# A change to a kernel

A Trainium2 kernel in raw Bass. Each change is traced through the code before it is run; then its result is given, and at the end why.

## The inputs

From the reference program:

~~~python
kernel_name = 'mk_cond_resid_d4_seqx_r4_557a2e'
~~~

The reference program's inputs, by name, type and shape:

~~~text
x: float32 [8, 256, 256]
itok_B_0_2: int32 [8]
fside_Bx8_0: float32 [8, 8]
condB_sharedgateprob: float32 [8]
itok_B_0_8: int32 [8]
itok_B_0_7: int32 [8]
L0_cond_expert_wi: float32 [4, 256, 1024]
L0_cond_expert_wo: float32 [4, 1024, 256]
L0_cond_share_wi: float32 [3, 256, 1024]
L0_cond_share_wo: float32 [3, 1024, 256]
L0_cond_gate_vecs: float32 [3, 4]
L0_cond_gate_w1: float32 [1024, 256]
L0_cond_gate_w2: float32 [256, 4]
L1_cond_Wg: float32 [8, 256, 1024]
L1_cond_Wu: float32 [8, 256, 1024]
L1_cond_Wd: float32 [8, 1024, 256]
L1_cond_Sg: float32 [256, 1024]
L1_cond_Su: float32 [256, 1024]
L1_cond_Sd: float32 [1024, 256]
L2_cond_W1: float32 [10, 256, 64]
L2_cond_b1: float32 [10, 64]
L2_cond_W2: float32 [10, 64, 256]
L2_cond_b2: float32 [10, 256]
L2_cond_gamma: float32 [10, 256]
L2_cond_beta: float32 [10, 256]
L3_cond_weight: float32 [8, 256, 256]
L3_cond_bias: float32 [8, 256]
~~~

## The kernel

This version passes the check below. Parts that the changes do not touch are left out, as marked.

~~~python
import concourse.bass as bass
from concourse import mybir
from contextlib import ExitStack
B, S, D, F = 8, 256, 256, 1024
P = 128
DT = D // P
FT = F // P
NB = 4
BLK = B * S // NB
NSH = 3
NE1 = 9
A2 = 64
# ... lines 13 to 16 left out
L0_STEPS = NJ * FT
L0_ALL = NB * L0_STEPS
EX_STEPS = 4 * FT
EX_CH = EX_STEPS // 2
SUMS = [0, 1, 0, 1, 0, 1, 0]
PLAIN0 = 4 + 4 * NSH
LAST_JOBS = [(0, BLK), (BLK, BLK), (2 * BLK, BLK), (3 * BLK, S), (3 * BLK + S, S)]
NS = NE1 - 1
PAIRS = FT // 2
NSS = NS * 2 * PAIRS
GU_AT = [0, 1, 3, 4]
D_AT = [2, 2, 5, 5]
L1_CH = 6
SLOT = 18 * 1024
TILES = [(0, 0), (1, 1), (1, 0), (0, 1)]
RING = [0, 1, 2, 0]
STAGES = ["x2a", "x2b", "up", "hid", "down", "res", "square", "scale", "var", "eps", "diag", "rstd",
# ... lines 34 to 43 stand in the diff
    q = (k + 1) // 2
    if k == 0 or (k % 2 == 1) != (q % 4 == 0):
        return None
    if first and q == 5 or last_block and q in (9, EX_CH):
        return None
    return q
def local_step(k):
    return FT * job_of_expert(k // FT) + k % FT
def stream_table():
    sh = lambda j, m, h: ("plain", 1 + 4 * j + 2 * h + m)
    t = [("plain", 0), sh(0, 0, 0), sh(0, 1, 0), sh(0, 0, 1), sh(0, 1, 1),
         sh(1, 0, 0), sh(1, 1, 0), sh(1, 0, 1), ("expert", 0), ("expert", 1), ("expert", 2), ("expert", 3), ("expert", 4), ("expert", 5),
# ... lines 56 to 64 left out
def build(nc, xT_d, sh_d, ex_d, l1_d, types_d, types_row_d, gvec_d, gw1_d, gw2_d, prob_d, sgate_d, w1_d, w2_d, b1_d, cols_d, w3_d, bias_d, ident_d, out_d):
# ... lines 66 to 81 left out
    W = place("weights", [P, 6, 2, FT * D], f32r)
# ... lines 83 to 86 left out
    xh = place("x_hi", [P, DT, B * S], f32r)
    xl = place("x_lo", [P, DT, B * S], f32r)
    acc = place("shared_sums", [P, NSH, DT, BLK], f32)
    gw1 = place("gate_w1", [P, 8, D], f32)
    hid = place("hidden", [P, 2, 2, BLK], f32r)
# ... lines 92 to 126 left out
    dnl = [place(f"last_down{s}", [P, 2, 2, D], f32r, over="weights", skip=(48 + 4 * s) * K1) for s in range(PAIRS)]
    ostage = place("out_stage", [P, 2, 4, D], f32, over="weights", skip=8 * K1)
    w3 = [place(f"l3_w{b}", [P, 2, DT * D], f32r, over="weights", skip=(4 * b if b < 2 else 64 + 4 * (b - 2)) * K1)
          for b in range(B)]
    w2 = [place(f"l2_w2_{b}", [A2, 2, D], f32r, over=where_in, skip=2 * K1 * at)
          for b, (where_in, at) in enumerate([("hidden", 2), ("hidden", 3), ("expert_in", 2), ("expert_in", 3),
                                              ("weights", 46), ("weights", 47), ("expert_out", 2), ("expert_out", 3)])]
    biasb = place("l3_bias", [P, B, D], f32, over="shared_sums")
    diag = place("rstd_diag", [P, 4, P], f32, over="shared_sums", skip=4 * B * D)
    ident = place("ident", [P, P], f32, over="shared_sums", skip=4 * B * D + 16 * P)
    small = 4 * B * D + 20 * P
    cols = place("l2_cols", [P, B, 6], f32, over="shared_sums", skip=small)
    b1 = place("l2_b1", [A2, B], f32, over="shared_sums", skip=small + 192)
    var = place("variance", [P, 4], f32, over="shared_sums", skip=small + 224)
    rstd = place("rstd", [P, 4], f32, over="shared_sums", skip=small + 256)
# ... lines 142 to 151 left out
    with ctx:
        def bank(name, n):
            return ctx.enter_context(nc.psum_tensor(name, [P, n, 512], f32))
        def sem(name):
            return ctx.enter_context(nc.semaphore(name))
        up_ps = bank("up", 4)
        sums = [bank("sum0", 2), bank("sum1", 2)]
        unit_ps = [sums[0], sums[0], sums[0], up_ps[:, 2:4], sums[0]]
        raw_full = [sem(f"raw_full{i}") for i in range(RAW)]
        warm = sem("warm")
        const_full, gw1_full = sem("const_full"), sem("gw1_full")
        idx_full = sem("idx_full")
        consts = sem("consts")
        softp = sem("softp")
        softe = sem("softe")
        w_hi, w_lo = sem("w_hi"), sem("w_lo")
        exin_hi, exin_lo = sem("exin_hi"), sem("exin_lo")
        exout_hi, exout_lo = sem("exout_hi"), sem("exout_lo")
        up_done, down_done = sem("up_done"), sem("down_done")
        hid_hi, hid_lo = sem("hid_hi"), sem("hid_lo")
        sum_taken = sem("sum_taken")
        silu_done, gated_done = sem("silu_done"), sem("gated_done")
        gate_part, gate_up, gate_prod, gate_logits = sem("gate_part"), sem("gate_up"), sem("gate_prod"), sem("gate_logits")
        gate_shift, gate_exp = sem("gate_shift"), sem("gate_exp")
        x_mixed, x_hi, x_lo = sem("x_mixed"), sem("x_hi_done"), sem("x_lo_done")
        chain = sem("dve_chain")
        small_full = sem("small_full")
        x2_done, x2_hi, x2_lo = sem("x2_done"), sem("x2_hi"), sem("x2_lo")
        ident_full, w3_added = sem("ident_full"), sem("w3_added")
        w2_centered, b2_sum, b2_done = sem("w2_centered"), sem("b2_sum"), sem("b2_done")
        l2_up, l2_hid, l2_down = sem("l2_up"), sem("l2_hid"), sem("l2_down")
        var_done = sem("var_done")
        centered, sq_low, sq_high = sem("centered"), sem("sq_low"), sem("sq_high")
# ... lines 185 to 190 stand in the diff
        c_done = [sem("gate_tiles"), sem("up_tiles")]
        sil_done, gat_done, hi_done, lo_done = sem("silu_tiles"), sem("gated_tiles"), sem("tile_hi"), sem("tile_lo")
        w_sum, xt_sum, xt_hi, xt_lo = sem("w_sums"), sem("x_sums"), sem("x_sums_hi"), sem("x_sums_lo")
        out_ready, stored = sem("out_ready"), [sem("stored0"), sem("stored1")]
        def ss_of(e, j, s):
            return (2 * e + j) * PAIRS + s
        def x_block_of(j, i):
            return slice((2 * j + i) * BLK, (2 * j + i + 1) * BLK)
        def gate_ps(tb):
            return sums[0 if isinstance(tb, int) and tb == NB else 1]
        def ex_slot(n):
            return slice(n // 2 % 2 * S, (n // 2 % 2 + 1) * S)
        def last_steps(step, hooks):
            for T in range(40):
                job = T // FT
                step(T, *LAST_JOBS[job])
                for h in hooks.get(T, []):
                    h()
        def placed(stages):
# ... lines 210 to 216 stand in the diff
            return b + 3
# ... lines 218 to 223 stand in the diff
        def raw_fill(key):
            return 16 * (AT[key] // RAW + 1)
        def late_fill(b):
            key = ("plain", PLAIN0 + L1_CH * NE1 + b)
            before = sum(1 for bb in range(b) if raw_slot(("plain", PLAIN0 + L1_CH * NE1 + bb)) == raw_slot(key))
            return raw_fill(key) + 32 * (before + 1)
        SMALL = 5
        late_small = 3 * B
        @block.sync
        def _(sp):
            def chunk_free(key, more=0):
                c = AT[key] - RAW
# ... lines 236 to 265 left out
            for kind, n in STREAM[:EX_CH + PLAIN0]:
# ... lines 267 to 273 left out
                elif n == 0 or n > 4 * NSH:
# ... lines 275 to 290 left out
            sp.wait_ge(a_done[1], 4 * NSS)
            sp.dma_start(ident[:], ident_d).then_inc(ident_full, 16)
            for b in range(B):
# ... lines 294 to 299 left out
                sp.dma_start(cols[:, b], cols_d[langs[b]]).then_inc(small_full, 16)
                sp.dma_start(b1[:, b:b + 1], b1_d[langs[b]]).then_inc(small_full, 16)
                sp.dma_start(biasb[:, b], bias_d[subjs[b]].to_broadcast([P, D])).then_inc(small_full, 16)
            for i in range(len(LAST_JOBS)):
                _, _, t, c, n = unit(i)
                for part in range(2):
                    h = n // 2
                    sp.wait_ge(out_ready, 2 * i + part + 1)
                    sp.dma_start(out_d[t + part * h:t + (part + 1) * h].rearrange("(q p) n -> p q n", p=P),
                                 ostage[:, i % 2, (c + part * h) // P:(c + (part + 1) * h) // P]).then_inc(stored[i % 2], 16)
            sp.wait_ge(stored[0], 96)
            sp.wait_ge(stored[1], 64)
        @block.tensor
        def _(pe):
# ... lines 314 to 356 left out
            def l0_down(tb, n, first):
# ... lines 358 to 371 left out
                if job[0] == "shared":
                    N = BLK
# ... lines 374 to 376 left out
                else:
                    N = S
# ... lines 379 to 409 left out
            def pair_down(k, d):
                e, j, s = k // (2 * PAIRS), k // PAIRS % 2, k % PAIRS
                f, to = TILES[d]
                pe.wait_ge(lo_done, 4 * k + d + 1)
                if j == 0:
                    pe.wait_ge(w_lo, PLAIN0 + L1_CH * e + D_AT[s] + 1)
                if s == 0 and d < 2:
                    pe.wait_ge(sum_taken, NB * NJ + 2 * (2 * e + j) - 1 + to)
                    if k == 0 and to:
                        pe.wait_ge(gate_shift, NB)
                for m in range(DT):
                    c = slice(m * P, (m + 1) * P)
                    last = product(sums[1 - to][:, m, :], dn[s][:, 0, f, c], dn[s][:, 1, f, c], hi[:, d], lo[:, d],
                                   s == 0 and d < 2, s == PAIRS - 1 and d >= 2)
                last.then_inc(d_done, 1)
# ... lines 425 to 430 left out
            def pair_up(e, j, s):
                k = ss_of(e, j, s)
                t0, t1 = x_block_of(j, 0), x_block_of(j, 1)
                r11, r21, r22 = (xh[:, 0, t0], xl[:, 0, t0]), (xh[:, 1, t0], xl[:, 1, t0]), (xh[:, 1, t1], xl[:, 1, t1])
                x1, x2, x3, x4 = ((xt[j][:, 0, i], xt[j][:, 1, i]) for i in range(4))
                A, Bk = (up_ps[:, 0], up_ps[:, 2]), (up_ps[:, 1], up_ps[:, 3])
                def first_products(m):
                    if k == 0:
                        pe.wait_ge(hid_lo, L0_ALL - 3 + 2 * m)
                    else:
                        pe.wait_ge((sil_done, gat_done)[m], 4 * k)
                    block_product(A[m], s, m, 0, r11, True).then_inc(a_done[m], 1)
                    if k == 0:
                        pe.wait_ge(hid_lo, L0_ALL - 2 + 2 * m)
                    else:
                        pe.wait_ge(c_done[m], 3 * k)
                    block_product(Bk[m], s, m, 1, r21, True).then_inc(b_done[m], 1)
                def second_products(m):
                    pe.wait_ge(q_done[m], 3 * k + 1)
                    block_product(A[m], s, m, 4, x2, False).then_inc(a_done[m], 1)
                    pe.wait_ge(c_done[m], 3 * k + 1)
                    block_product(Bk[m], s, m, 5, x3, True).then_inc(b_done[m], 1)
                def third_products(m):
                    pe.wait_ge(q_done[m], 3 * k + 2)
                    block_product(A[m], s, m, 3, x1, False).then_inc(a_done[m], 1)
                    pe.wait_ge(q_done[m], 3 * k + 3)
                    block_product(Bk[m], s, m, 2, x4, False).then_inc(b_done[m], 1)
                def fourth_product(m):
                    pe.wait_ge(c_done[m], 3 * k + 2)
                    block_product(A[m], s, m, 6, r22, False).then_inc(a_done[m], 1)
                def earlier(d):
                    if k:
                        pair_down(k - 1, d)
# ... lines 464 to 482 left out
                earlier(2)
                if fresh:
                    pe.wait_ge(xt_lo, 4 * j + 4)
                third_products(0)
                third_products(1)
                if k == 0:
                    gate_first(NB)
                earlier(3)
                if fresh:
                    pe.wait_ge(x_lo, 2 * j + 2)
                fourth_product(0)
# ... lines 494 to 507 stand in the diff
                        c = slice(b * P, (b + 1) * P)
                        last = product(ps, gul[f // 2][:, 0, m, c], gul[f // 2][:, 1, m, c],
                                       xh[:, dt, tok:tok + N], xl[:, dt, tok:tok + N], dt == 0, dt == DT - 1)
                last.then_inc(up_done, 1)
            def last_down(n, N):
                pe.wait_ge(hid_lo, L0_ALL + n + 1)
                job, f = n // FT, n % FT
                if f == 0:
                    if job:
                        pe.wait_ge(x2_done, DT * job)
                    else:
                        pe.wait_ge(sum_taken, NB * NJ + 4 * NS - 1)
                if n < FT and n % 2 == 0:
                    pe.wait_ge(w_lo, PLAIN0 + L1_CH * NS + D_AT[n // 2] + 1)
                for dt in range(DT):
                    c = slice(dt * P, (dt + 1) * P)
                    last = product(sums[1][:, dt, 0:N], dnl[f // 2][:, 0, f % 2, c], dnl[f // 2][:, 1, f % 2, c],
                                   hi[:, f % 2, 0:N], lo[:, f % 2, 0:N], f == 0, f == FT - 1)
                last.then_inc(down_done, 1)
            def b2_stage():
                pe.wait_ge(small_full, 16 * late_small)
                pe.wait_ge(sum_taken, NB * NJ + 4 * NS)
                pe.matmul(unit_ps[0][:, 1, 0:DT * B], ones[:], cols[:, :, 0:DT], start=True, stop=True).then_inc(b2_sum, 1)
            def l2_up_stage(i):
                b0, nb, t0, c0, n = unit(i)
                pe.wait_ge(w_lo, PLAIN0 + L1_CH * NE1 + b0 + nb)
                if i in (1, 2):
                    pe.wait_ge(out_ready, 2 * i)
                if i == 4:
                    pe.wait_ge(out_ready, 6)
                for b in range(b0, b0 + nb):
                    t, c = slice(b * S, (b + 1) * S), slice(b % 2 * S, (b % 2 + 1) * S)
                    for dt in range(DT):
                        m = slice(dt * A2, (dt + 1) * A2)
                        if b == b0:
                            pe.wait_ge(x2_lo, DT * i + dt + 1)
                        last = product(unit_ps[i][0:A2, 0, c], w1r[:, b, 0, m], w1r[:, b, 1, m],
                                       xh[:, dt, t], xl[:, dt, t], dt == 0, dt == DT - 1)
                last.then_inc(l2_up, 1)
            def l2_down_stage(i):
                b0, nb, t0, c0, n = unit(i)
                if i == 0:
                    pe.wait_ge(b2_done, 1)
                for m in (1, 0):
                    if m == 0:
                        pe.wait_ge(l2_hid, i + 1)
                    for dt in range(DT):
                        for part in (xh, xl):
                            pe.matmul(unit_ps[i][:, m, c0:c0 + n], minus_mean[:], part[:, dt, t0:t0 + n],
                                      start=dt == 0 and part is xh, stop=False, skip_group_check=True)
                for b in range(b0, b0 + nb):
                    c = slice(b % 2 * S, (b % 2 + 1) * S)
                    for m in range(DT):
                        out, k = unit_ps[i][:, m, c], slice(m * P, (m + 1) * P)
                        pe.matmul(out, w2[b][:, 0, k], u[:, 0, c], start=False, stop=False, skip_group_check=True)
                        pe.matmul(out, w2[b][:, 0, k], u[:, 1, c], start=False, stop=False, skip_group_check=True)
                        last = pe.matmul(out, w2[b][:, 1, k], u[:, 0, c], start=False, stop=True, skip_group_check=True)
                last.then_inc(l2_down, 1)
            def var_stage(i):
                b0, nb, t0, c0, n = unit(i)
                pe.wait_ge(sq_low, i + 1)
                pe.wait_ge(sq_high, i + 1)
                for q in range(c0 // P, (c0 + n) // P):
# ... lines 571 to 574 left out
            def rstd_stage(i):
                b0, nb, t0, c0, n = unit(i)
                pe.wait_ge(diag_done, i + 1)
                pe.matmul(unit_ps[i][:, 1, c0:c0 + n], ones[:],
                          diag[:, c0 // P:(c0 + n) // P].rearrange("p q n -> p (q n)"),
                          start=True, stop=True).then_inc(rstd_bc, 1)
            def l3_stage(i, part):
                b0, nb, t0, c0, n = unit(i)
                half = n // P // 2
                for q in range(c0 // P + part * half, c0 // P + (part + 1) * half):
                    b = b0 + (q - c0 // P) // 2
                    t = slice(t0 - c0 + q * P, t0 - c0 + (q + 1) * P)
                    out = unit_ps[i][:, part, q % half * D:(q % half + 1) * D]
                    for dt in range(DT):
                        c = slice(dt * D, (dt + 1) * D)
                        if q == c0 // P:
                            pe.wait_ge(x3_lo, DT * i + dt + 1)
                        pe.matmul(out, xh[:, dt, t], w3[b][:, 0, c], start=dt == 0, stop=False)
# ... lines 593 to 598 stand in the diff
            l0_block(NB - 1)
            for e in range(NS):
                for j in range(2):
# ... lines 602 to 614 stand in the diff
            for T in range(40, 60):
                if T < 42:
                    last_down(T - 2, S)
                for h in hooks.get(T, []):
                    h()
        @block.scalar
        def _(act):
            A = nc.scalar.activation
            def plain_hi(o, dst, more=0, fills=0):
                key = ("plain", o)
                act.wait_ge(raw_full[raw_slot(key)], raw_fill(key) + fills)
                src = raw[:, raw_slot(key)]
                if len(dst.shape) == 3:
                    src = src.rearrange("p (d n) -> p d n", d=DT)
                A(dst, src, ACT.Copy).then_inc(w_hi, 1)
# ... lines 630 to 632 left out
            def x_hi0(o):
                tb = 0 if o == 0 else o - 4 * NSH
                plain_hi(o, xh[:, :, tb * BLK:(tb + 1) * BLK])
            def expert_hi(ring, part, s, q, tb, loop):
# ... lines 637 to 640 left out
                A(ring[:, q % 2, 0], raw[:, raw_slot(key), part * 512:(part + 1) * 512], ACT.Copy).then_inc(s, 1)
            def exout_hook(q, tb, loop):
                if q > 1:
                    act.wait_ge(down_done, L0_STEPS * tb + local_step(2 * q - 3) + 1)
                elif not (isinstance(tb, int) and tb == 0):
                    act.wait_ge(down_done, L0_STEPS * tb)
                expert_hi(exout, 1, exout_hi, q, tb, loop)
            def mixed_hi(tb):
                act.wait_ge(x_mixed, tb)
                p = (tb - 1) * BLK
                sl = slice(p, p + BLK) if isinstance(tb, int) else bass.ds(p, BLK)
                A(xh[:, :, sl], x[:, :, sl], ACT.Copy).then_inc(x_hi, 1)
            def gate_exps(tb):
                act.wait_ge(gate_shift, tb)
                A(gexp[:].rearrange("p b c -> p (b c)"), gexp[:].rearrange("p b c -> p (b c)"), ACT.Exp).then_inc(gate_exp, 1)
            def l0_block(tb, hooks, first=False, last_block=False):
                loop = not isinstance(tb, int)
                for n in range(L0_STEPS):
                    kind, j = L0_JOBS[n // FT]
                    N = BLK if kind == "shared" else S
                    step = L0_STEPS * tb + n
                    act.wait_ge(up_done, step + 1)
                    if kind == "expert" and n % FT >= 2:
                        act.wait_ge(down_done, step - 3)
                    elif not (first and n < 2):
                        act.wait_ge(down_done, step - 1)
                    c = slice(0, BLK) if kind == "shared" else ex_slot(n)
                    A(hid[:, n % 2, 0, c], up_ps[:, n % 4, 0:N], ACT.Relu).then_inc(hid_hi, 1)
                    k = FT * j + n % FT
# ... lines 670 to 682 left out
            A(mhalf[:], mhalf[:], ACT.Copy).then_inc(warm, 1)
            def vec_exp():
                act.wait_ge(softp, 1)
                A(gp[:], gp[:], ACT.Exp, scale=10.0).then_inc(softe, 1)
# ... lines 687 to 700 left out
            def xt_hi_part(j, i):
                act.wait_ge(xt_sum, 4 * j + i + 1)
                A(xt[j][:, 0, i], xs[j][:, i], ACT.Copy).then_inc(xt_hi, 1)
            def raw_pairs(o, lo_b, hi_b):
                return raw[:, raw_slot(("plain", o))].rearrange("p (m n) -> p m n", m=2)[:, :, lo_b * P:hi_b * P]
            def gate_up_hi(e, s):
# ... lines 707 to 710 left out
                A(gu[s][:, 0, :, 3 * P:7 * P], ws[s][:, :, 3 * P:7 * P], ACT.Copy).then_inc(w_hi, 1)
# ... lines 712 to 720 left out
            def last_gate_up_hi(s):
# ... lines 722 to 726 left out
                A(gul[s][:, 0], raw_pairs(o, 0, 4), ACT.Copy).then_inc(w_hi, 1)
# ... lines 728 to 741 left out
            def copied(m, out, ps):
                A(out, ps, ACT.Copy).then_inc(q_done[m], 1)
            def silu(k, i, src):
                A(cg[:, RING[i]], src, ACT.Silu).then_inc(sil_done, 1)
            def tile_hi(k, i):
                act.wait_ge(gat_done, 4 * k + i + 1)
                if k:
                    act.wait_ge(d_done, 4 * (k - 1) + i + 1)
                A(hi[:, i], cu[:, i], ACT.Copy).then_inc(hi_done, 1)
# ... lines 751 to 757 left out
            def pair_tiles(e, j, s):
                k = ss_of(e, j, s)
                act.wait_ge(a_done[0], 4 * k + 1)
                if k:
                    act.wait_ge(gat_done, 4 * k)
# ... lines 763 to 769 left out
                act.wait_ge(c_done[0], 3 * k + 1)
# ... lines 771 to 775 left out
                copied(0, cg[:, 1], up_ps[:, 1])
# ... lines 777 to 779 left out
                copied(1, cu[:, 2], up_ps[:, 2])
                act.wait_ge(b_done[1], 3 * k + 2)
                copied(1, cu[:, 1], up_ps[:, 3])
# ... lines 783 to 785 left out
                act.wait_ge(c_done[0], 3 * k + 2)
                silu(k, 1, cg[:, 1])
                act.wait_ge(c_done[0], 3 * k + 3)
# ... lines 789 to 796 left out
                silu(k, 3, up_ps[:, 0])
# ... lines 798 to 802 left out
            tile_hi(NSS - 1, 3)
            def last_tile(n, N):
                f = n % FT
                act.wait_ge(up_done, L0_ALL + n + 1)
                if n >= 2:
                    act.wait_ge(gated_done, n - 1)
                A(cg[:, f % 2, 0:N], up_ps[:, f % 2, 0:N], ACT.Silu).then_inc(silu_done, 1)
                act.wait_ge(gated_done, n + 1)
                if n >= 2:
                    act.wait_ge(down_done, L0_ALL + n - 1)
                else:
                    act.wait_ge(d_done, 4 * (NSS - 1) + n + 1)
                A(hi[:, f % 2, 0:N], cu[:, f % 2, 0:N], ACT.Copy).then_inc(hid_hi, 1)
            def late_hi(b):
# ... lines 817 to 819 left out
                act.wait_ge(d_done, 4 * NSS)
                A(w3[b][:, 0], raw[:, s, 0:512], ACT.Copy)
                A(w1r[:, b, 0], raw[:, s, 512:640], ACT.Copy)
                act.wait_ge(w2_centered, b + 1)
                A(w2[b][:, 0], raw[0:A2, s, 640:896], ACT.Copy).then_inc(w_hi, 1)
            def unit_hi(ready, done, i, dt):
                b0, nb, t0, c0, n = unit(i)
                act.wait_ge(ready, DT * i + dt + 1)
                A(xh[:, dt, t0:t0 + n], x[:, dt, t0:t0 + n], ACT.Copy).then_inc(done, 1)
            def scale_stage(i):
                b0, nb, t0, c0, n = unit(i)
                act.wait_ge(sq_low, i + 1)
                act.wait_ge(sq_high, i + 1)
                for b in range(b0, b0 + nb):
                    c = slice(b % 2 * S, (b % 2 + 1) * S)
# ... lines 835 to 842 stand in the diff
            hooks[0] = [lambda: last_gate_up_hi(2)]
            hooks[1] = [lambda: last_gate_up_hi(3)]
            hooks[2] = [lambda: last_down_hi(2)]
            last_steps(lambda T, tok, N: last_tile(T, N), hooks)
            for T in range(40, 60):
                for h in hooks.get(T, []):
                    h()
        @block.gpsimd
        def _(pool):
            def lo_part(dst, src, hi):
                return nc.gpsimd.tensor_tensor(dst, src, hi.bitcast(f32), ALU.subtract)
            def expert_lo(q, tb, loop):
# ... lines 855 to 858 left out
            def mixed_lo(tb):
                pool.wait_ge(x_hi, tb)
                p = (tb - 1) * BLK
                sl = slice(p, p + BLK) if isinstance(tb, int) else bass.ds(p, BLK)
                lo_part(xl[:, :, sl], x[:, :, sl], xh[:, :, sl]).then_inc(x_lo, 1)
# ... lines 864 to 875 left out
            def x_sums(j):
                a, b = x_block_of(j, 0), x_block_of(j, 1)
                x1, x2, x3, x4 = (xs[j][:, i] for i in range(4))
                G(x1, x[:, 0, b], x[:, 0, a], ALU.subtract).then_inc(xt_sum, 1)
                pool.wait_ge(xt_sum, 4 * j + 1)
                G(x2, x[:, 1, b], x1, ALU.subtract).then_inc(xt_sum, 1)
                G(x3, x[:, 1, b], x[:, 0, b], ALU.subtract).then_inc(xt_sum, 1)
                pool.wait_ge(xt_sum, 4 * j + 2)
                G(x4, x[:, 1, a], x2, ALU.subtract).then_inc(xt_sum, 1)
# ... lines 885 to 888 left out
            def weight_sums(e, s):
# ... lines 890 to 900 left out
                G(s1, l21, l22, ALU.add).then_inc(w_sum, 1)
                pool.wait_ge(w_sum, base + 1)
                G(s2, s1, l11, ALU.subtract).then_inc(w_sum, 1)
                G(s3, l11, l21, ALU.subtract).then_inc(w_sum, 1)
                pool.wait_ge(w_sum, base + 2)
                G(s4, l12, s2, ALU.subtract).then_inc(w_sum, 1)
# ... lines 907 to 931 left out
            pool.wait_ge(up_done, L0_STEPS * (NB - 1) + FT)
# ... lines 933 to 977 left out
            for i in range(len(LAST_JOBS)):
                b0, nb, t0, c0, n = unit(i)
                q = slice(c0 // P, (c0 + n) // P)
                c = slice(c0, c0 + n)
                pool.wait_ge(centered, DT * i + 1)
                nc.gpsimd.tensor_tensor(sq[:, 0, c], y[:, 0, c], y[:, 0, c], ALU.mult).then_inc(sq_low, 1)
                pool.wait_ge(var_eps, i + 1)
                nc.gpsimd.tensor_tensor(rstd[:, q], var[:, q], mhalf[:, q], ALU.pow).then_inc(rstd_done, 1)
        @block.vector
        def _(dve):
# ... lines 988 to 993 left out
            def plain_lo(o, dst, hi, more=0):
# ... lines 995 to 999 left out
                V.tensor_tensor(dst, src, hi.bitcast(f32), ALU.subtract).then_inc(w_lo, 1)
# ... lines 1001 to 1009 left out
            def constants():
# ... lines 1011 to 1013 left out
                V.tensor_tensor(gp[:], gvec[:], gmax[:].rearrange("p (t o) -> p t o", o=1).to_broadcast([P, 3, 4]),
                                ALU.subtract).then_inc(softp, 1)
# ... lines 1016 to 1037 left out
            def l0_take(tb, jj):
                kind, j = L0_JOBS[jj]
                pair = sums[SUMS[jj]]
                dve.wait_ge(down_done, L0_STEPS * tb + FT * (jj + 1))
# ... lines 1042 to 1051 left out
                if s == 0:
                    V.tensor_scalar(ex, pair[:, :, 0:S], w, None, ALU.mult).then_inc(sum_taken, 1)
                else:
                    V.scalar_tensor_tensor(ex, pair[:, :, 0:S], w, ex, ALU.mult, ALU.add).then_inc(sum_taken, 1)
# ... lines 1056 to 1082 left out
            def gate_shifted(tb):
# ... lines 1084 to 1086 left out
                V.tensor_tensor(gexp[:], lg, glmax[:].rearrange("p (b o) -> p b o", o=1).to_broadcast([P, 2, 4]),
                                ALU.subtract).then_inc(gate_shift, 1)
# ... lines 1089 to 1129 left out
            def l0_block(tb, hooks={}, first=False, last_block=False):
                loop = not isinstance(tb, int)
                for n in range(L0_STEPS):
                    jj = n // FT
                    kind, j = L0_JOBS[jj]
                    N = BLK if kind == "shared" else S
# ... lines 1136 to 1139 left out
                    V.scalar_tensor_tensor(hid[:, n % 2, 1, c], up_ps[:, n % 4, 0:N], 0.0,
                                           hid[:, n % 2, 0, c].bitcast(f32), ALU.max, ALU.subtract).then_inc(hid_lo, 1)
# ... lines 1142 to 1156 left out
            def expert_lo(q, tb, loop):
# ... lines 1158 to 1160 left out
                V.tensor_tensor(exout[:, q % 2, 1], raw[:, s, 512:1024], exout[:, q % 2, 0].bitcast(f32),
                                ALU.subtract).then_inc(exout_lo, 1)
# ... lines 1163 to 1172 left out
            c0 = n_chain[0]
# ... lines 1174 to 1188 left out
            def added(m, i, ps):
                t = (cg[:, RING[i]], cu[:, i])[m]
                V.tensor_tensor(t, ps, t, ALU.add).then_inc(c_done[m], 1)
            def gated_tile(k, i, up):
                dve.wait_ge(sil_done, 4 * k + i + 1)
                V.tensor_tensor(cu[:, i], up, cg[:, RING[i]], ALU.mult).then_inc(gat_done, 1)
            def tile_lo(k, i):
                dve.wait_ge(hi_done, 4 * k + i + 1)
                V.tensor_tensor(lo[:, i], cu[:, i], hi[:, i].bitcast(f32), ALU.subtract).then_inc(lo_done, 1)
            def pair_tiles(e, j, s):
# ... lines 1199 to 1214 left out
                dve.wait_ge(c_done[1], 3 * k + 1)
# ... lines 1216 to 1226 left out
                for m in range(2):
                    dve.wait_ge(a_done[m], 4 * k + 3)
                    dve.wait_ge(q_done[m], 3 * k + 3)
                    added(m, 1, up_ps[:, 2 * m])
                    dve.wait_ge(b_done[m], 3 * k + 3)
                    added(m, 2, up_ps[:, 2 * m + 1])
                dve.wait_ge(c_done[1], 3 * k + 2)
                gated_tile(k, 1, cu[:, 1])
                dve.wait_ge(c_done[1], 3 * k + 3)
# ... lines 1236 to 1241 left out
                gated_tile(k, 3, up_ps[:, 2])
# ... lines 1243 to 1256 left out
            tile_lo(NSS - 1, 2)
            tile_lo(NSS - 1, 3)
            def last_take(job, tok, N):
                e = NE1 - 1
                dve.wait_ge(down_done, L0_ALL + FT * (job + 1))
                for dt in range(DT):
                    for h in range(N // S):
                        xb = x[:, dt, tok + h * S:tok + (h + 1) * S]
                        b = tok // S + h
                        last = V.scalar_tensor_tensor(xb, sums[1][:, dt, h * S:(h + 1) * S],
                                                      coef[:, e, b:b + 1], xb, ALU.mult, ALU.add)
                    last.then_inc(x2_done, 1)
            def last_tile(n, N):
                f = n % FT
                uu = up_ps[:, 2 + f % 2, :] if N == BLK else up_ps[:, f % 2, S:2 * S]
                dve.wait_ge(silu_done, n + 1)
                if n == 0:
                    dve.wait_ge(lo_done, 4 * NSS)
                V.tensor_tensor(cu[:, f % 2, 0:N], uu, cg[:, f % 2, 0:N], ALU.mult).then_inc(gated_done, 1)
# ... lines 1276 to 1286 stand in the diff
                w = raw[0:A2, s, 640:896]
                linked(V.tensor_reduce(w2s[:], w, AX.X, ALU.add))
                V.scalar_tensor_tensor(w, w2s[:].to_broadcast([A2, D]), -1.0 / D, w, ALU.mult,
                                       ALU.add).then_inc(w2_centered, 1)
            def center_b2():
                V.tensor_scalar(minus_mean[:], ones[:], -1.0 / D, None, ALU.mult)
                dve.wait_ge(b2_sum, 1)
                linked(V.tensor_reduce(b2s[:], unit_ps[0][:, 1, 0:DT * B].rearrange("p (b t) -> p b t", t=DT), AX.X, ALU.add))
                V.scalar_tensor_tensor(b2c[:], b2s[:].rearrange("p (b t) -> p b t", t=1).to_broadcast([P, B, DT]),
                                       -1.0 / D, cols[:, :, 0:DT], ALU.mult, ALU.add).then_inc(b2_done, 1)
            def late_lo(b):
                o = PLAIN0 + L1_CH * NE1 + b
# ... lines 1299 to 1301 left out
                V.tensor_tensor(w3[b][:, 1], raw[:, s, 0:512], w3[b][:, 0].bitcast(f32), ALU.subtract)
                V.tensor_tensor(w1r[:, b, 1], raw[:, s, 512:640], w1r[:, b, 0].bitcast(f32), ALU.subtract)
                V.tensor_tensor(w2[b][:, 1], raw[0:A2, s, 640:896], w2[b][:, 0].bitcast(f32),
                                ALU.subtract).then_inc(w_lo, 1)
            def unit_lo(ready, done, i, dt):
                b0, nb, t0, c0, n = unit(i)
                dve.wait_ge(ready, DT * i + dt + 1)
                V.tensor_tensor(xl[:, dt, t0:t0 + n], x[:, dt, t0:t0 + n], xh[:, dt, t0:t0 + n].bitcast(f32),
                                ALU.subtract).then_inc(done, 1)
            def hid_stage(i):
                b0, nb, t0, c0, n = unit(i)
                dve.wait_ge(l2_up, i + 1)
                for b in range(b0, b0 + nb):
                    c = slice(b % 2 * S, (b % 2 + 1) * S)
                    last = V.tensor_scalar(ru[:, c], unit_ps[i][0:A2, 0, c], b1[:, b:b + 1], 0.0, ALU.add, ALU.max)
                linked(last)
                c = slice(c0, c0 + n)
                linked(V.tensor_copy(u[:, 0, c], ru[:, c]))
                V.tensor_tensor(u[:, 1, c], ru[:, c], u[:, 0, c].bitcast(f32), ALU.subtract).then_inc(l2_hid, 1)
            def res_stage(i):
                b0, nb, t0, c0, n = unit(i)
# ... lines 1323 to 1325 left out
                for dt in range(DT):
                    for b in range(b0, b0 + nb):
                        c = slice(b % 2 * S, (b % 2 + 1) * S)
                        last = V.scalar_tensor_tensor(y[:, dt, c], unit_ps[i][:, dt, c], b2c[:, b, dt:dt + 1],
                                                      x[:, dt, b * S:(b + 1) * S], ALU.add, ALU.add)
                    last.then_inc(centered, 1)
            def square_stage(i):
                b0, nb, t0, c0, n = unit(i)
                c = slice(c0, c0 + n)
                dve.wait_ge(centered, DT * (i + 1))
                V.tensor_tensor(sq[:, 1, c], y[:, 1, c], y[:, 1, c], ALU.mult).then_inc(sq_high, 1)
            def eps_stage(i):
                b0, nb, t0, c0, n = unit(i)
                dve.wait_ge(var_done, i + 1)
                qs = slice(c0 // P, (c0 + n) // P)
                V.tensor_scalar(var[:, qs], unit_ps[i][:, 1, qs], 1.0 / D, 1e-5, ALU.mult, ALU.add).then_inc(var_eps, 1)
            def diag_stage(i):
                b0, nb, t0, c0, n = unit(i)
                dve.wait_ge(rstd_done, i + 1)
                for q in range(c0 // P, (c0 + n) // P):
                    last = V.tensor_scalar(diag[:, q], ident[:], rstd[:, q:q + 1], None, ALU.mult)
                last.then_inc(diag_done, 1)
            def norm_stage(i):
                b0, nb, t0, c0, n = unit(i)
                c = slice(c0, c0 + n)
                dve.wait_ge(y_scaled, i + 1)
                dve.wait_ge(rstd_bc, i + 1)
                for dt in range(DT):
                    V.tensor_tensor(y[:, dt, c], unit_ps[i][:, 1, c], y[:, dt, c], ALU.mult).then_inc(normed, 1)
            def add_stage(i):
                b0, nb, t0, c0, n = unit(i)
                for dt in range(DT):
                    dve.wait_ge(normed, DT * i + dt + 1)
                    for b in range(b0, b0 + nb):
                        c = slice(b % 2 * S, (b % 2 + 1) * S)
# ... lines 1361 to 1366 stand in the diff
                q = c0 // P + part * half
                b = b0 + (q - c0 // P) // 2
                dve.wait_ge(l3_done, 2 * i + part + 1)
                if i >= 2 and not part:
                    dve.wait_ge(stored[i % 2], 32 * (i // 2))
                V.tensor_tensor(ostage[:, i % 2, q:q + half],
                                unit_ps[i][:, part, 0:half * D].rearrange("p (q n) -> p q n", q=half),
                                biasb[:, b:b + 1].to_broadcast([P, half, D]), ALU.add).then_inc(out_ready, 1)
            hooks = placed({"x2a": lambda i: unit_lo(x2_hi, x2_lo, i, 0), "x2b": lambda i: unit_lo(x2_hi, x2_lo, i, 1),
# ... lines 1376 to 1382 stand in the diff
            hooks.setdefault(10, []).insert(0, center_b2)
            last_steps(lambda T, tok, N: last_tile(T, N), hooks)
            for T in range(40, 60):
                if T == 42:
                    last_take(4, *LAST_JOBS[4])
                for h in hooks.get(T, []):
                    h()
def kernel(**inputs):
    import numpy as np
    import concourse.bacc as bacc
    from concourse import mybir
    from concourse.bass_utils import run_bass_kernel_spmd
    v = {k: np.asarray(a) for k, a in inputs.items()}
    def by_rows(w):
        n = w.shape[0]
        return w.reshape(n, DT, P, FT, P).transpose(0, 2, 3, 1, 4).reshape(n, P, FT * D)
    def by_hidden(w):
        n = w.shape[0]
        return w.reshape(n, FT, P, D).transpose(0, 2, 1, 3).reshape(n, P, FT * D)
# ... lines 1402 to 1412 left out
    both = np.stack([gates, ups], axis=3).transpose(0, 2, 1, 3, 4, 5).reshape(NE1, PAIRS, P, CH)
    downs = cat("L1_cond_Wd", "L1_cond_Sd").reshape(NE1, 2, 4, P, D).transpose(0, 1, 3, 2, 4).reshape(NE1, 2, P, CH)
    l1 = np.stack([both[:, 0], both[:, 1], downs[:, 0], both[:, 2], both[:, 3], downs[:, 1]], axis=1).reshape(-1, P, CH)
    col = lambda a: a.reshape(-1, DT, P).transpose(0, 2, 1)
    arrays = {
# ... lines 1418 to 1422 left out
        "gw1": v["L0_cond_gate_w1"].reshape(8, P, D).transpose(1, 0, 2),
# ... lines 1424 to 1429 left out
        "cols": np.concatenate([col(v["L2_cond_b2"]), col(v["L2_cond_gamma"]), col(v["L2_cond_beta"])], axis=2),
        "w3": v["L3_cond_weight"].transpose(0, 2, 1).reshape(-1, DT, P, D).transpose(0, 2, 1, 3).reshape(-1, P, DT * D),
# ... lines 1432 to 1438 left out
    out = nc.dram_tensor("out", (B * S, D), mybir.dt.float32, kind="ExternalOutput").ap()
    build(nc, ap["xT"], ap["shared"], ap["experts"], ap["l1"], ap["types"], ap["types_row"], ap["gvec"], ap["gw1"],
          ap["gw2"], ap["prob"], ap["sgate"], ap["w1"], ap["w2"], ap["b1"], ap["cols"], ap["w3"],
# ... lines 1442 to 1444 left out
~~~

## The check

Each version is built for the chip and then run in the instruction-level simulator with its race detector on. The run must end, and the outputs must be finite and agree with the reference within bounds. A version can fail by a data race, a semaphore race, a deadlock, NaN or inf, wrong values, a read of memory that it has not written, or a refusal by the build. The simulator fills memory that was never written with NaN and refuses most reads of bytes that still belong to an earlier tile.

## Change 1, to the kernel above

~~~diff
--- before.py
+++ after.py
@@ -34,10 +34,12 @@
           "norm", "add", "x3a", "x3b", "l3a", "outa", "l3b", "outb"]
 WHEN = [dict(zip(STAGES, at)) for at in (
     (10, 10, 11, 11, 12, 12, 12, 13, 13, 13, 13, 14, 14, 15, 15, 15, 16, 16, 17, 18),
-    (18, 18, 19, 19, 20, 20, 20, 21, 21, 21, 21, 22, 22, 23, 23, 23, 24, 25, 25, 26),
+    (18, 18, 19, 19, 20, 20, 20, 21, 21, 21, 21, 22, 22, 22, 23, 23, 24, 25, 25, 26),
     (26, 27, 28, 28, 30, 30, 30, 31, 32, 32, 32, 34, 34, 35, 36, 36, 37, 37, 38, 38),
-    (34, 34, 35, 36, 37, 37, 38, 38, 40, 40, 43, 44, 45, 48, 49, 49, 50, 52, 53, 56),
-    (42, 42, 43, 44, 45, 46, 47, 49, 48, 49, 51, 52, 53, 54, 55, 55, 56, 56, 57, 57))]
+    (34, 34, 35, 36, 37, 37, 37, 37, 38, 38, 39, 39, 39, 40, 43, 43, 46, 48, 46, 48))]
+WHEN += [{"x2a": 42, "x2b": 42, "up": 43, "hid": 44, "down": 45, "res": 46, "square": 46, "var": 47, "eps": 49,
+          "beta": 40, "part": 44, "split": 47, "scaled": 48, "biased": 49, "final": 50}]
+STAGES += ["beta", "part", "split", "scaled", "biased", "final"]
 def job_of_expert(j):
     return [i for i, (kind, n) in enumerate(L0_JOBS) if kind == "expert" and n == j][0]
 def exout_at(k, first, last_block):
@@ -185,6 +187,8 @@
         var_eps, rstd_done, diag_done, rstd_bc = sem("var_eps"), sem("rstd_done"), sem("diag_done"), sem("rstd_bc")
         y_scaled, normed, x3_done = sem("y_scaled"), sem("normed"), sem("x3_done")
         x3_hi, x3_lo, l3_done = sem("x3_hi"), sem("x3_lo"), sem("l3_done")
+        beta_hi, beta_lo, split_hi, split_lo = sem("beta_hi"), sem("beta_lo"), sem("split_hi"), sem("split_lo")
+        part_done, scaled_done, biased = sem("part_done"), sem("scaled_done"), sem("biased")
         a_done, b_done = [sem("gate_a"), sem("up_a")], [sem("gate_b"), sem("up_b")]
         d_done = sem("down_pair")
         q_done = [sem("gate_copied"), sem("up_copied")]
@@ -210,7 +214,7 @@
             hooks = {}
             for name in STAGES:
                 for u in range(len(WHEN)):
-                    if name in stages:
+                    if name in stages and name in WHEN[u]:
                         hooks.setdefault(WHEN[u][name], []).append((u, STAGES.index(name), stages[name]))
             return {T: [lambda f=f, u=u: f(u) for u, _, f in sorted(v, key=lambda c: c[:2])] for T, v in hooks.items()}
         def late_step(b):
@@ -218,6 +222,9 @@
         def unit(u):
             t, n = LAST_JOBS[u]
             return t // S, n // S, t, t % BLK, n
+        END = len(LAST_JOBS) - 1
+        END_B = B - 1
+        beta_at, split_at = slice(S, S + P), slice(0, S)
         block = ctx.enter_context(nc.Block())
         def raw_slot(key):
             return AT[key] % RAW
@@ -494,14 +501,15 @@
                 fourth_product(1)
             def last_up(n, tok, N):
                 f = n % FT
-                if n < 2:
-                    pe.wait_ge((sil_done, c_done[0])[n], (4, 3)[n] * NSS)
-                    pe.wait_ge((gat_done, c_done[1])[n], (4, 3)[n] * NSS)
-                else:
+                if n >= 2:
                     pe.wait_ge(gated_done, n - 1)
                 if n < FT and n % 2 == 0:
                     pe.wait_ge(w_lo, PLAIN0 + L1_CH * NS + GU_AT[n // 2] + 1)
                 for m in range(2):
+                    if n == 0:
+                        pe.wait_ge((sil_done, gat_done)[m], 4 * NSS)
+                    if n == 1:
+                        pe.wait_ge(c_done[m], 3 * NSS)
                     ps = up_ps[:, 2 * m + f % 2, :] if N == BLK else up_ps[:, f % 2, m * S:(m + 1) * S]
                     for dt in range(DT):
                         b = (0, 1, 3, 2)[f % 2 * 2 + dt]
@@ -593,6 +601,44 @@
                         pe.matmul(out, xh[:, dt, t], w3[b][:, 1, c], start=False, stop=False)
                         last = pe.matmul(out, xl[:, dt, t], w3[b][:, 0, c], start=False, stop=dt == DT - 1)
                 last.then_inc(l3_done, 1)
+            def beta_part(i):
+                pe.wait_ge(gated_done, 5 * FT - 1)
+                for dt in range(DT):
+                    pe.wait_ge(beta_hi, dt + 1)
+                    pe.wait_ge(beta_lo, dt + 1)
+                for q in range(2):
+                    out = up_ps[:, 0, q * D:(q + 1) * D]
+                    for dt in range(DT):
+                        c = slice(dt * D, (dt + 1) * D)
+                        bh, bl = xh[:, dt, beta_at], xl[:, dt, beta_at]
+                        pe.matmul(out, bh, w3[END_B][:, 0, c], start=dt == 0, stop=False, skip_group_check=True)
+                        pe.matmul(out, bh, w3[END_B][:, 1, c], start=False, stop=False, skip_group_check=True)
+                        pe.matmul(out, bl, w3[END_B][:, 0, c], start=False, stop=False, skip_group_check=True)
+            def x_part(i):
+                b0, nb, t0, c0, n = unit(i)
+                for q in range(2):
+                    out, t = up_ps[:, 0, q * D:(q + 1) * D], slice(t0 + q * P, t0 + (q + 1) * P)
+                    for dt in range(DT):
+                        c = slice(dt * D, (dt + 1) * D)
+                        pe.matmul(out, xh[:, dt, t], w3[b0][:, 0, c], start=False, stop=False, skip_group_check=True)
+                        pe.matmul(out, xh[:, dt, t], w3[b0][:, 1, c], start=False, stop=False, skip_group_check=True)
+                        last = pe.matmul(out, xl[:, dt, t], w3[b0][:, 0, c], start=False, stop=dt == DT - 1,
+                                         skip_group_check=True)
+                last.then_inc(part_done, 1)
+            def scaled_part(i):
+                b0, nb, t0, c0, n = unit(i)
+                pe.wait_ge(gated_done, 5 * FT)
+                for q in range(2):
+                    out, t = up_ps[:, 1, q * D:(q + 1) * D], slice(q * P, (q + 1) * P)
+                    for dt in range(DT):
+                        c = slice(dt * D, (dt + 1) * D)
+                        if q == 0:
+                            pe.wait_ge(split_hi, dt + 1)
+                            pe.wait_ge(split_lo, dt + 1)
+                        pe.matmul(out, xh[:, dt, t], w3[b0][:, 0, c], start=dt == 0, stop=False)
+                        pe.matmul(out, xh[:, dt, t], w3[b0][:, 1, c], start=False, stop=False)
+                        last = pe.matmul(out, xl[:, dt, t], w3[b0][:, 0, c], start=False, stop=dt == DT - 1)
+                    last.then_inc(scaled_done, 1)
             l0_block(0, first=True)
             with pe.Fori(1, NB - 1) as tb:
                 l0_block(tb)
@@ -602,13 +648,18 @@
                     for s in range(PAIRS):
                         pair_up(e, j, s)
             hooks = placed({"up": l2_up_stage, "down": l2_down_stage, "var": var_stage,
-                            "rstd": rstd_stage, "l3a": lambda i: l3_stage(i, 0), "l3b": lambda i: l3_stage(i, 1)})
+                            "rstd": rstd_stage, "l3a": lambda i: l3_stage(i, 0), "l3b": lambda i: l3_stage(i, 1),
+                            "beta": beta_part, "part": x_part, "scaled": scaled_part})
             hooks.setdefault(10, []).insert(0, b2_stage)
             def last_step(T, tok, N):
+                if T == 0:
+                    pair_down(NSS - 1, 0)
                 last_up(T, tok, N)
-                if T < 2:
-                    pair_down(NSS - 1, 2 * T)
-                    pair_down(NSS - 1, 2 * T + 1)
+                if T == 0:
+                    pair_down(NSS - 1, 1)
+                elif T == 1:
+                    pair_down(NSS - 1, 2)
+                    pair_down(NSS - 1, 3)
                 else:
                     last_down(T - 2, LAST_JOBS[(T - 2) // FT][1])
             last_steps(last_step, hooks)
@@ -835,8 +886,18 @@
                     for dt in range(DT):
                         last = A(y[:, dt, c], y[:, dt, c], ACT.Copy, scale=cols[:, b, 2 + dt:3 + dt])
                 last.then_inc(y_scaled, 1)
+            def beta_hi_part(i):
+                act.wait_ge(l3_done, 2)
+                for dt in range(DT):
+                    A(xh[:, dt, beta_at], cols[:, END_B, 4 + dt:5 + dt].to_broadcast([P, P]), ACT.Copy).then_inc(beta_hi, 1)
+            def split_hi_part(i):
+                b0, nb, t0, c0, n = unit(i)
+                for dt in range(DT):
+                    act.wait_ge(centered, DT * i + dt + 1)
+                    A(xh[:, dt, split_at], y[:, dt, c0:c0 + n], ACT.Copy,
+                      scale=cols[:, b0, 2 + dt:3 + dt]).then_inc(split_hi, 1)
             hooks = placed({"x2a": lambda i: unit_hi(x2_done, x2_hi, i, 0), "x2b": lambda i: unit_hi(x2_done, x2_hi, i, 1),
-                            "scale": scale_stage,
+                            "scale": scale_stage, "beta": beta_hi_part, "split": split_hi_part,
                             "x3a": lambda i: unit_hi(x3_done, x3_hi, i, 0), "x3b": lambda i: unit_hi(x3_done, x3_hi, i, 1)})
             for b in range(B):
                 hooks.setdefault(late_step(b), []).insert(0, lambda b=b: late_hi(b))
@@ -1276,11 +1337,11 @@
                 if n == 1:
                     pair_take(NSS - 1, 0)
                     pair_take(NSS - 1, 1)
-                if f == 1 and n > 1:
-                    last_take(n // FT - 1, *LAST_JOBS[n // FT - 1])
                 dve.wait_ge(hid_hi, L0_ALL + n + 1)
                 V.tensor_tensor(lo[:, f % 2, 0:N], cu[:, f % 2, 0:N], hi[:, f % 2, 0:N].bitcast(f32),
                                 ALU.subtract).then_inc(hid_lo, 1)
+                if f == 0 and n:
+                    last_take(n // FT - 1, *LAST_JOBS[n // FT - 1])
             def center_w2(b):
                 s = raw_slot(("plain", PLAIN0 + L1_CH * NE1 + b))
                 dve.wait_ge(raw_full[s], late_fill(b))
@@ -1361,6 +1422,33 @@
                         xb = x[:, dt, b * S:(b + 1) * S]
                         last = V.scalar_tensor_tensor(xb, xb, cols[:, b, 4 + dt:5 + dt], y[:, dt, c], ALU.add, ALU.add)
                     last.then_inc(x3_done, 1)
+            def beta_lo_part(i):
+                dve.wait_ge(l3_done, 2)
+                for dt in range(DT):
+                    dve.wait_ge(beta_hi, dt + 1)
+                    V.tensor_tensor(xl[:, dt, beta_at], cols[:, END_B, 4 + dt:5 + dt].to_broadcast([P, P]),
+                                    xh[:, dt, beta_at].bitcast(f32), ALU.subtract).then_inc(beta_lo, 1)
+            def split_lo_part(i):
+                b0, nb, t0, c0, n = unit(i)
+                for dt in range(DT):
+                    dve.wait_ge(split_hi, dt + 1)
+                    V.scalar_tensor_tensor(xl[:, dt, split_at], y[:, dt, c0:c0 + n], cols[:, b0, 2 + dt:3 + dt],
+                                           xh[:, dt, split_at].bitcast(f32), ALU.mult, ALU.subtract).then_inc(split_lo, 1)
+            def biased_stage(i):
+                b0, nb, t0, c0, n = unit(i)
+                dve.wait_ge(part_done, 1)
+                dve.wait_ge(stored[i % 2], 32 * (i // 2))
+                V.tensor_tensor(ostage[:, i % 2, c0 // P:c0 // P + 2], up_ps[:, 0].rearrange("p (q n) -> p q n", q=2),
+                                biasb[:, b0:b0 + 1].to_broadcast([P, 2, D]), ALU.add).then_inc(biased, 1)
+            def final_stage(i):
+                b0, nb, t0, c0, n = unit(i)
+                dve.wait_ge(biased, 1)
+                dve.wait_ge(rstd_done, i + 1)
+                for part in range(2):
+                    q = c0 // P + part
+                    dve.wait_ge(scaled_done, part + 1)
+                    V.scalar_tensor_tensor(ostage[:, i % 2, q], up_ps[:, 1, part * D:(part + 1) * D], rstd[:, q:q + 1],
+                                           ostage[:, i % 2, q], ALU.mult, ALU.add).then_inc(out_ready, 1)
             def out_stage(i, part):
                 b0, nb, t0, c0, n = unit(i)
                 half = n // P // 2
@@ -1376,7 +1464,8 @@
                             "hid": hid_stage, "res": res_stage, "square": square_stage, "eps": eps_stage,
                             "diag": diag_stage, "norm": norm_stage, "add": add_stage,
                             "x3a": lambda i: unit_lo(x3_hi, x3_lo, i, 0), "x3b": lambda i: unit_lo(x3_hi, x3_lo, i, 1),
-                            "outa": lambda i: out_stage(i, 0), "outb": lambda i: out_stage(i, 1)})
+                            "outa": lambda i: out_stage(i, 0), "outb": lambda i: out_stage(i, 1),
+                            "beta": beta_lo_part, "split": split_lo_part, "biased": biased_stage, "final": final_stage})
             for b in range(B):
                 hooks.setdefault(late_step(b), []).insert(0, lambda b=b: late_lo(b))
                 hooks.setdefault(late_step(b) - 1, []).append(lambda b=b: center_w2(b))
~~~

### Trace

1. Hunks in order.
- WHEN/STAGES: units 1 and 3 are rescheduled. Unit 4 loses its late stages and gains beta 40, part 44, split 47, scaled 48, biased 49, final 50.
- Semaphores: seven are added.
- `placed`: it skips stages absent from a unit. `END_B`=7, `beta_at`=256:384, `split_at`=0:256.
- `last_up`: the first two steps wait per m, on up_ps banks 0..3.
- PE: `beta_part` and `x_part` (bank 0), `scaled_part` (bank 1). The last `pair_down` calls are reordered.
- ACT: hi parts into xh.
- DVE: `last_take` moves from f==1 to f==0 and after the lo write. Lo parts into xl are added, with `biased_stage` and `final_stage` on ostage.

2. `last_up` waits. At n=0 the output is `up_ps[:, 2 * m + f % 2, :]`: bank 0, then bank 2. Bank 0 is last read by `silu(k, 3, up_ps[:, 0])`, covered by sil_done 4*NSS. Bank 2 is last read by `gated_tile(k, 3, up_ps[:, 2])`, covered by gat_done 4*NSS. At n=1 banks 1 and 3 are last read by `added(m, 2, up_ps[:, 2 * m + 1])`, covered by c_done[m] 3*NSS. Each bank has its own reader's count.

3. `pair_down` order. The PE now issues d=0, last_up 0, d=1, last_up 1, d=2, d=3, so d_done still counts in order. ACT's `last_tile` n=0 waits 4(NSS-1)+1 and n=1 waits +2, the readers of hi[:,0] and hi[:,1]. Neither `last_up` needs a DVE tile value that depends on d=2 or d=3. This closes.

4. Does the moved `last_take` deadlock? At n=8 DVE waits down_done L0_ALL+8, that is `last_down(7)`, issued at PE T=9 after `last_up(9)`. That needs gated_done 8 (already made in tile 8), while `last_down(7)` needs hid_lo L0_ALL+8, made by tile 7. PE hooks at T=8 are none. At T=16 `l3a` of unit 0 needs x3_lo from DVE T=15, and at T=24 unit 1's needs T=23. At T=32 `var` of unit 2 needs squares from T=30. `last_down(8)` at T=10 needs x2_done 2, which the take at n=8 gives. No cycle; job 3's take at n=32 likewise precedes x2a at 34.

5. Unit 3's new times. up 35, hid 36, down 37, squares 37, var 38, eps 38, diag and rstd 39, norm 39, add 40. Each PE stage waits only on DVE hooks of an equal or earlier T, apart from `var_stage`'s wait for Pool's sq_low, and `last_up(39)` waits gated_done 38, whose tile precedes the DVE hooks of T=38. Banks 2 and 3 are not used by jobs 3 and 4 (N=S takes banks 0 and 1). This closes.

6. Are beta's source and destination safe? ACT waits `l3_done, 2`, so both unit 0 parts have finished reading xh and xl tokens 0:512. DVE waits the same. cols was already consumed by unit 0's stages, after PE's small_full wait. w3[7] is filled by `late_hi(7)` and `late_lo(7)` at T=10, and PE waits beta_lo, incremented by DVE at T=40 behind that lo write; `late_lo` reads w3[7][:,0] and w2, so ACT's fill comes before it. Bank 0 was last read for n=38, and `gated_done, 5 * FT - 1` = 39 covers it.

7. Bank 0's accumulation. `beta_part` runs q=0 on columns 0:256 and q=1 on columns 256:512 of `up_ps[:, 0, q * D:(q + 1) * D]`. Both halves lie in one 512-word bank. The first product of each q has `start=dt == 0`.
- q=0, dt=0: start clears the bank's bits, writes columns 0:256 and sets their bits. Five more products accumulate, so columns 0:256 hold beta times w3.
- q=1, dt=0: start again. By the Trainium skill's PSUM page, a starting matmul clears the written bits over the whole 2 KiB bank in every quadrant it writes, leaving the data. All 128 partitions are written, so the bits of columns 0:256 become clear. Columns 256:512 are then set.

Does the q=0 half survive until it is extended? At T=44 `x_part` issues its q=0, dt=0 product with `start=False`. The same page says such a matmul overwrites where the bit is clear. So beta's sum in columns 0:256 is replaced by the first x product, and the remaining five products add to that. In q=1 the bits are still set, and beta is kept. `skip_group_check=True` only asks for the check to be skipped.

`biased_stage` then reads bank 0 once and `final_stage` adds the scaled term. No other line adds beta for unit 4: `add` is absent from WHEN[4]. Tokens 1792..1919 therefore lack beta @ w3, while 1920..2047 have it.

8. Contrast with `l2_down_stage`: it starts once per bank (`start=dt == 0 and part is xh` over c0:c0+n) and the later halves all use start=False, so it never restarts a bank with an open half. The finding of step 7 is specific to the new code.

9. `scaled_part` in bank 1. Each q closes before the next starts, and the second start keeps the data of columns 0:256, so values survive. But `last.then_inc(scaled_done, 1)` is inside the q loop, and `final_stage` part 0 waits only scaled_done 1. Can DVE read bank 1 while PE writes its other half? No wait forbids it. In time, DVE has unit 3's two outputs, eps, biased and Pool's pow between split_lo and final, against six matmuls on PE. An overlap is possible but improbable. The columns are disjoint, so only a bank-level check could object.

10. Split, biased and final. `split_hi` waits centered 9 and 10, and `split_lo` follows it. Tokens 0:256 were released by l3_done 2, already waited on by both engines. y of unit 4 is unscaled here, and the scale by gamma is applied in both halves of the split. var at 47, eps at 49, Pool's rstd, then final at 50: in order. `stored[0]` 64 guards the stage buffer. out_ready reaches 10, as sync's last wait needs.

11. Weighing. Waits, schedule and buffers close. The bank sharing in step 9 is only possible on an unlikely schedule. The lost beta term in step 7 occurs on every schedule, is finite, and touches 128 output rows. It would escape only if the drawn beta were zero or too small for the bounds, which the printed lines do not show. The forecast is wrong values.

Verdict before the run: it gives wrong values (chance of passing: 14 in 100).

### Result

The version failed with a data race.

~~~text
PsumBankConflict: PSUM bank conflict (core 0): DVE READ(up) and the earlier PE WRITE(up) both use PSUM bank 1, partitions 0-31, and nothing orders them: the earlier instruction is PE instruction #7945 and engine DVE is only synchronized with PE instructions through #7939.
Prior Instruction I-10689 :  PE Matmult out=[dt.float32@up_set+768:[[2048, 128], [1, 256]]] in=[dt.float32r@l3_w7_117_set+256:[[1024, 128], [1, 256]], dt.float32r@x_lo_55_set+2176:[[4096, 128], [1, 128]]] start_tensor_calc=False stop_tensor_calc=True tile_size=(128, 128) tile_position=(0, 0)  update:S[scaled_done]++1
Current Instruction I-18992 : DVE TensorScalarPtr wait:S[scaled_done]>=1 out=[dt.float32@out_stage_109_set+512:[[2048, 128], [1, 256]]] in=[dt.float32@up_set+512:[[2048, 128], [1, 256]], dt.float32@rstd_132_set+2:[[4, 128], [1, 1]], dt.float32@out_stage_109_set+512:[[2048, 128], [1, 256]]] op0=AluOpType.mult reverse0=False op1=AluOpType.add reverse1=False apply_transpose=False is_tensor_scalar_addr=False is_scalar_tensor_tensor=True is_tensor_tensor_scan=False negate_second_output=False  update:S[out_ready]++1
~~~

## Trying a fix

Step 9 named this fault: `scaled_done` 1 orders DVE only through PE #7939, while #7945, the write at up+768, remains open on bank 1. `final_stage` must await both increments. Step 7's lost beta sum needs its own cure: `beta_part` may start bank 0 only once.

~~~diff
--- before.py
+++ after.py
@@ -612,5 +612,5 @@
                         c = slice(dt * D, (dt + 1) * D)
                         bh, bl = xh[:, dt, beta_at], xl[:, dt, beta_at]
-                        pe.matmul(out, bh, w3[END_B][:, 0, c], start=dt == 0, stop=False, skip_group_check=True)
+                        pe.matmul(out, bh, w3[END_B][:, 0, c], start=q == 0 and dt == 0, stop=False, skip_group_check=True)
                         pe.matmul(out, bh, w3[END_B][:, 1, c], start=False, stop=False, skip_group_check=True)
                         pe.matmul(out, bl, w3[END_B][:, 0, c], start=False, stop=False, skip_group_check=True)
@@ -1447,5 +1447,5 @@
                 for part in range(2):
                     q = c0 // P + part
-                    dve.wait_ge(scaled_done, part + 1)
+                    dve.wait_ge(scaled_done, 2)
                     V.scalar_tensor_tensor(ostage[:, i % 2, q], up_ps[:, 1, part * D:(part + 1) * D], rstd[:, q:q + 1],
                                            ostage[:, i % 2, q], ALU.mult, ALU.add).then_inc(out_ready, 1)
~~~

Both halves of bank 1 are complete before either final read, and PE issues exactly two `scaled_done` increments, so no deadlock arises. In bank 0 the first start clears all bits; q=1 then overwrites its cleared columns and `x_part` extends both halves. The remaining risk is an ordering or value fault in left-out lines that the first message hid. The printed waits and counts close, so a pass is likely. Chance of passing: 83 in 100.

The patched version passed the check.

The pass confirms that `dve.wait_ge(scaled_done, 2)` cures the conflict: DVE reads bank 1 only after both halves. It gives up overlap of part 0's read with q=1's products, which one shared bank does not allow. The single start in `beta_part` agrees with the PSUM page, but its need for this check is not proven; nor was the version run on a chip.

## Why change 1 failed

The rule is the check's own, as its message states it: two engines on one bank and the same partitions need an order, even at disjoint columns. Before the change `l3_stage` gave each part its own bank and incremented once, after its last product. On a chip, the Trainium skill's PSUM page says such a coincidence raises `PSUM_COLLISION` and mostly corrupts the read; whether it occurs depends on timing.

The trace in hindsight. Step 9 found the very pair and asked the right question. It then went wrong by weighing time: "An overlap is possible but improbable". The check needs only that nothing orders the two, and wait value 1 against an increment per half settles that whatever the timing. Its last sentence, that "only a bank-level check could object", is also false: by the PSUM page a chip raises the collision at disjoint columns of one bank too, where the two accesses share a quadrant. `l3_stage` was the contrast: in the units of `BLK` tokens each part also writes two halves of one bank, but its increment stands outside the q loop.

Step 11 repeated that weighing ("only possible on an unlikely schedule"), wrongly wrote that the waits close, and ranked step 7's wrong values first. Step 4 has a slip that does not change its result: `gated_done` 8 is made in tile 7, not in tile 8. The failing run stopped at the bank conflict, and the patched version has one start, so neither shows whether the doubled start would have failed this check. Step 7's rule about cleared bits stands by the PSUM page.

To carry over. When a change signals a reader after each half of one PSUM bank, check that waits order the other engine's access against every write to that bank in the same partitions; judge it by waits, not by likely timing or by columns.
